# A change to a kernel

A Trainium2 kernel in Tile. Each change is traced through the code before it is run; then its result is given, and at the end why.

## The inputs

From the reference program:

~~~python
kernel_name = 'mk_seq_preln_d1_jaxref_r8_71c02e'
~~~

The reference program's inputs, by name, type and shape:

~~~text
L0_attn_x: float32 [2, 1024, 256]
L0_attn_q_kernel: float32 [256, 256]
L0_attn_k_kernel: float32 [256, 64]
L0_attn_v_kernel: float32 [256, 64]
L0_attn_out_kernel: float32 [256, 256]
L0_ffn_gate_w: float32 [60, 256]
L0_ffn_shared_gate_w: float32 [1, 256]
L0_ffn_w13: float32 [60, 352, 256]
L0_ffn_w2: float32 [60, 256, 176]
L0_ffn_se_gate_up_w: float32 [1408, 256]
L0_ffn_se_down_w: float32 [256, 704]
~~~

## The kernel

This version passes the check below.

~~~python
from contextlib import ExitStack
import concourse.bass as bass
import concourse.tile as tile
from concourse import mybir
from concourse.masks import make_identity
from concourse._compat import with_exitstack
F32 = mybir.dt.float32
BF16 = mybir.dt.bfloat16
I32 = mybir.dt.int32
AF = mybir.ActivationFunctionType
ALU = mybir.AluOpType
AX = mybir.AxisListType
PSUM = bass.MemoryType.PSUM
P = 128
B, T, C = 2, 1024, 256
NT = B * T // P
TPB = T // P
NH, NKV, H = 16, 4, 16
G = NH // NKV
CC = C // P
QB = 512
NQ = T // QB
E, I = 60, 176
ISH = 704
NC2 = -(-ISH // P)
TOPK = 4
IB = I - P
W1C = 2 * P + 64 + IB
LN_EPS = 1e-5
RMS_EPS = 1e-6
FB = 512
RB = 4
CAP = 208
SP = CAP // 2
OB = -(-(NT * P - CAP) // P)
EC = E * CAP
SLT, TOK = C, C + TOPK
XR = C + 16
NEWTON = 3
NONE = 1e6
@with_exitstack
def attention_moe_kernel(
    ctx: ExitStack,
    tc: tile.TileContext,
    x: bass.AP,
    wqkv: bass.AP,
    wout: bass.AP,
    wgate: bass.AP,
    wexp: bass.AP,
    ws1: bass.AP,
    ws2: bass.AP,
    rope: bass.AP,
    odd: bass.AP,
    tri: bass.AP,
    out: bass.AP,
):
    nc = tc.nc
    xt = x.flatten_outer_dims().rearrange("(n p) c -> p n c", p=P)
    ot = out.flatten_outer_dims().rearrange("(n p) c -> p n c", p=P)
    def pool(name, bufs, side="left", space=None):
        kw = {"side": side} if space is None else {"space": space}
        s = ExitStack()
        return s.enter_context(tc.tile_pool(name=name, bufs=bufs, reuse_waits="tile", **kw)), s
    const = ctx.enter_context(tc.tile_pool(name="const", bufs=1, side="left"))
    small = ctx.enter_context(tc.tile_pool(name="small", bufs=4, side="left"))
    wpool = ctx.enter_context(tc.tile_pool(name="wpool", bufs=4, side="left"))
    acc = const.tile([P, NT, C], F32, name="acc")
    ident = const.tile([P, P], F32, name="ident")
    wgate_sb = const.tile([P, CC, E + 1], F32, name="wgate_sb")
    dram = ctx.enter_context(tc.tile_pool(name="dram", bufs=1, space=bass.MemoryType.DRAM))
    xg = dram.tile([EC + E * OB * P, XR], F32, name="xg")
    yt = dram.tile([TOPK * NT * P, C], F32, name="yt")
    def row_stats(src, mv, i):
        st = small.tile([P, nc.vector.BN_STATS_DIM], F32, tag="st", name=f"st{i}")
        nc.vector.bn_stats(st, src)
        nc.vector.bn_aggr(mv, st)
    def rsqrt_of(dst, var, eps, n):
        rows = eps if isinstance(eps, tuple) else (eps,)
        dims = [P, n] if len(rows) == 1 else [P, len(rows), n]
        v = small.tile(dims, F32, tag=f"rs_v{len(rows)}", name="rs_v")
        y = small.tile(dims, F32, tag=f"rs_y{len(rows)}", name="rs_y")
        t = small.tile(dims, F32, tag=f"rs_t{len(rows)}", name="rs_t")
        if len(rows) == 1:
            nc.vector.tensor_scalar_add(v, var, eps)
        else:
            for k, f in enumerate(rows):
                nc.vector.tensor_scalar_add(v[:, k, :], var[:, k, :], f)
        nc.vector.tensor_scalar(
            y.bitcast(I32), v.bitcast(I32), -0.5, 1597463007.0, ALU.mult, ALU.add
        )
        for k in range(NEWTON):
            nc.vector.tensor_mul(t, y, y)
            nc.vector.scalar_tensor_tensor(t, t, -0.5, v, ALU.mult, ALU.mult)
            nc.vector.scalar_tensor_tensor(
                dst if k == NEWTON - 1 else y, t, 1.5, y, ALU.add, ALU.mult
            )
    for a, b in ((0, 2), (2, 4), (4, 8), (8, NT)):
        nc.sync.dma_start(acc[:, a:b, :], xt[:, a:b, :])
    make_identity(nc, ident)
    ends_of, ends_s = pool("ends", 1, "right")
    att, att_s = pool("att", 1, "right")
    pj, pj_s = pool("pj", 2, "right")
    wqkv_sb = pj.tile([P, CC, NH * H + 2 * NKV * H], F32, name="wqkv_sb", bufs=1)
    nc.scalar.dma_start(wqkv_sb, wqkv.rearrange("(c p) n -> p c n", p=P))
    rope_sb = pj.tile([P, TPB, 2 * H], F32, name="rope_sb", bufs=1)
    nc.scalar.dma_start(rope_sb, rope)
    odd_sb = const.tile([P, 1], I32, name="odd_sb")
    nc.sync.dma_start(odd_sb, odd)
    wout_sb = ends_of.tile([P, G // 2, C], F32, name="wout_sb")
    nc.sync.dma_start(wout_sb, wout)
    nc.sync.dma_start(wgate_sb, wgate.rearrange("(c p) n -> p c n", p=P))
    tri_sb = const.tile([P, P], F32, name="tri_sb")
    nc.sync.dma_start(tri_sb, tri)
    qpad = [pj.tile([P, G, NKV, 32], F32, name=f"qpad{i}", bufs=1) for i in range(2)]
    kpad = [pj.tile([P, RB, NKV, 32], F32, name=f"kpad{i}", bufs=1) for i in range(2)]
    vaug = att.tile([P, NT, NKV, 3 * H], F32, name="vaug")
    for t in (kpad[0], qpad[0], qpad[1]):
        nc.gpsimd.memset(t, 0.0)
    nc.gpsimd.memset(vaug[:, :, :, H : 2 * H], 1.0)
    nc.gpsimd.memset(kpad[1], 0.0)
    void = pj.tile([SP, 2, XR], F32, name="void", bufs=1)
    nc.gpsimd.memset(void, 0.0)
    nc.gpsimd.memset(void[:, :, TOK : TOK + 1], NONE)
    for e in range(E):
        rows = xg[e * CAP : (e + 1) * CAP, :].rearrange("(t p) c -> p t c", p=SP)
        nc.sync.dma_start(rows, void)
    zero = pj.tile([P, 2, C], F32, name="zero", bufs=1)
    nc.gpsimd.memset(zero, 0.0)
    for i in range(TOPK * NT // 2):
        rows = yt[2 * i * P : 2 * (i + 1) * P, :].rearrange("(t p) c -> p t c", p=P)
        nc.sync.dma_start(rows, zero)
    base = const.tile([P, E], F32, name="base")
    base2 = const.tile([P, E], F32, name="base2")
    base3 = const.tile([P, E], F32, name="base3")
    slotid = const.tile([SP, 2 * E], F32, name="slotid")
    rowno = const.tile([P, OB], F32, name="rowno")
    kplace = const.tile([P, TOPK], F32, name="kplace")
    tokno = const.tile([P, NT], F32, name="tokno")
    for t, pattern, first, by_row in (
        (base, [[CAP, E]], 1, 0),
        (base2, [[OB * P - CAP, E]], EC - CAP, 0),
        (base3, [[OB * P, E]], 1 + EC - CAP, 0),
        (slotid, [[CAP, E], [SP, 2]], 1, 1),
        (rowno, [[P, OB]], CAP, 1),
        (kplace, [[NT * P, TOPK]], 0, 0),
        (tokno, [[P, NT]], 0, 1),
    ):
        nc.gpsimd.iota(
            t,
            pattern,
            base=first,
            channel_multiplier=by_row,
            allow_small_or_imprecise_dtypes=True,
        )
    tri_b = const.tile([P, P], BF16, name="tri_b")
    nc.gpsimd.tensor_copy(tri_b, tri_sb)
    ones_b = const.tile([P, P], BF16, name="ones_b")
    nc.gpsimd.memset(ones_b, 1.0)
    pad = const.tile([P, RB, 8 - TOPK], F32, name="pad")
    for f in range(8 - TOPK):
        nc.gpsimd.memset(pad[:, :, f : f + 1], -1.0 - f)
    took = const.tile([P, NT, E], BF16, name="took")
    before = const.tile([P, NT + 1, E], BF16, name="before")
    nc.gpsimd.memset(before[:, 0, :], 0.0)
    mv2 = const.tile([P, NT, 2], F32, name="mv2")
    rstd2 = const.tile([P, NT], F32, name="rstd2")
    sg = const.tile([P, NT], F32, name="sg")
    wk = const.tile([P, NT, TOPK], F32, name="wk")
    idx = const.tile([P, NT, TOPK], I32, name="idx")
    cnt = const.tile([P, E], F32, name="cnt")
    nblk = const.tile([1, E + 1], I32, name="nblk")
    mv = const.tile([P, NT, 2], F32, name="mv")
    rstd = const.tile([P, NT], F32, name="rstd")
    ss = const.tile([P, 2, NT], F32, name="ss")
    rqk = const.tile([P, 2, NT], F32, name="rqk")
    qk0, qk0_s = pool("qk0", 1, "left")
    qT = [(qk0, att)[b].tile([P, G, T], F32, name=f"qT{b}") for b in range(B)]
    kT = [(qk0, att)[b].tile([P, T], F32, name=f"kT{b}") for b in range(B)]
    ps_misc, ps_misc_s = pool("ps_misc", 1, space=PSUM)
    ps_sc, ps_sc_s = pool("ps_sc", 3, space=PSUM)
    ps_av, ps_av_s = pool("ps_av", 1, space=PSUM)
    def bank(n, name):
        return ps_misc.tile([P, n], F32, tag="misc", name=name)
    def any_bank(n, name):
        return ps_sc.tile([P, 2 * QB], F32, tag="sc", name=name)[:, 0:n]
    def project(tiles, bank, first):
        copy = nc.scalar.copy if first else nc.vector.tensor_copy
        of = slice(tiles[0], tiles[-1] + 1)
        set_ = tiles[0] // RB
        b, c0 = tiles[0] // TPB, tiles[0] % TPB * P
        hh = H // 2
        turns = ((0, hh, H), (hh, 0, H + hh))
        for k, i in enumerate(tiles):
            row_stats(acc[:, i, :], mv[:, i, :], i)
            if k % 2 and not first:
                yield
        rsqrt_of(rstd[:, of], mv[:, of, 1], LN_EPS, RB)
        if not first:
            yield
        xn, xnT = {}, {}
        for k, i in enumerate(tiles):
            xn[i] = pj.tile([P, C], F32, tag="xn", bufs=RB, name=f"xn{i}")
            nc.vector.tensor_scalar(
                xn[i], acc[:, i, :], mv[:, i, 0:1], rstd[:, i : i + 1], ALU.subtract, ALU.mult
            )
        yield
        for k in range(0, RB, 2):
            tp = bank(2 * CC * P, f"xtp{tiles[k]}").rearrange("p (t c n) -> p t c n", t=2, c=CC)
            for t in range(2):
                for c in range(CC):
                    nc.tensor.transpose(
                        tp[:, t, c, :], xn[tiles[k + t]][:, c * P : (c + 1) * P], ident
                    )
            both = pj.tile([P, 2, CC, P], F32, tag="xnT", name=f"xnT{tiles[k]}")
            copy(both, tp)
            for t in range(2):
                xnT[tiles[k + t]] = both[:, t]
            yield
        rope_of = rope_sb[:, tiles[0] % TPB : tiles[0] % TPB + RB, :]
        u = pj.tile([P, RB, G + 1, NKV, H], F32, tag="u", name=f"u{set_}")
        t2 = pj.tile([P, RB, NH, H], F32, tag="t2", name=f"t2_{set_}")
        def heads(k):
            return u[:, k, 0:G].rearrange("p j g h -> p (j g) h")
        def cos(k, n):
            return rope_of[:, k, None, 0:H].to_broadcast([P, n, H])
        def turn(k):
            q1 = pj.tile([P, NH, H], F32, tag="q1", name=f"q1_{tiles[k]}")
            nc.vector.tensor_tensor(q1, heads(k), cos(k, NH), ALU.mult)
            nc.vector.tensor_add(t2[:, k], q1, t2[:, k])
        for k, i in enumerate(tiles):
            pq = bank(384, f"pq{i}")
            for c in range(CC):
                nc.tensor.matmul(
                    pq, lhsT=xnT[i][:, c, :], rhs=wqkv_sb[:, c, :], start=c == 0, stop=c == CC - 1
                )
            nc.vector.tensor_copy(u[:, k].rearrange("p j g h -> p (j g h)"), pq[:, 0:320])
            nc.vector.tensor_copy(
                vaug[:, i].rearrange("p g (w h) -> p g w h", w=3)[:, :, 0:3:2, :],
                pq[:, 320:384]
                .rearrange("p (g w h) -> p g w h", g=NKV, w=1)
                .to_broadcast([P, NKV, 2, H]),
            )
            for s, (part, f) in enumerate(
                ((u[:, k, 0:G], 1.0 / (NH * H)), (u[:, k, G], 0.25))
            ):
                sq = pj.tile([P, G, NKV, H], F32, tag="sq", bufs=1, name=f"sq{i}_{s}")
                sq = sq if s == 0 else sq[:, 0]
                if first:
                    nc.scalar.activation(
                        sq, part, AF.Square, scale=f**0.5, accum_out=ss[:, s, i : i + 1]
                    )
                else:
                    nc.vector.scalar_tensor_tensor(
                        sq, part, f, part, ALU.mult, ALU.mult, accum_out=ss[:, s, i : i + 1]
                    )
            for to, fr, s0 in turns:
                nc.gpsimd.tensor_tensor(
                    t2[:, k, :, to : to + hh],
                    heads(k)[:, :, fr : fr + hh],
                    rope_of[:, k, None, s0 : s0 + hh].to_broadcast([P, NH, hh]),
                    ALU.mult,
                )
            if first and k:
                turn(k - 1)
            yield
        k1 = pj.tile([P, RB, NKV, H], F32, tag="k1", bufs=1, name=f"k1_{set_}")
        k2 = pj.tile([P, RB, NKV, H], F32, tag="k2", bufs=1, name=f"k2_{set_}")
        nc.vector.tensor_tensor(
            k1, u[:, :, G], rope_of[:, :, None, 0:H].to_broadcast([P, RB, NKV, H]), ALU.mult
        )
        for to, fr, s0 in turns:
            nc.vector.tensor_tensor(
                k2[:, :, :, to : to + hh],
                u[:, :, G, :, fr : fr + hh],
                rope_of[:, :, None, s0 : s0 + hh].to_broadcast([P, RB, NKV, hh]),
                ALU.mult,
            )
        nc.vector.tensor_add(kpad[set_ % 2][:, :, :, 0:H], k1, k2)
        if first:
            turn(RB - 1)
        tp = bank(RB * P, f"ktp{set_}").rearrange("p (t n) -> p t n", t=RB)
        for k in range(RB):
            nc.tensor.transpose(
                tp[:, k, :], kpad[set_ % 2][:, k].rearrange("p g h -> p (g h)"), ident
            )
        copy(kT[b][:, c0 : c0 + RB * P], tp.rearrange("p t n -> p (t n)"))
        rsqrt_of(rqk[:, :, of], ss[:, :, of], (RMS_EPS, H * RMS_EPS), RB)
        yield
        def queries(k):
            i = tiles[k]
            rq = rqk[:, 0, i : i + 1]
            to = qpad[i % 2][:, :, :, 0:H].rearrange("p j g h -> p (j g) h")
            if first:
                nc.vector.tensor_scalar_mul(to, t2[:, k], rq)
                return
            q1 = pj.tile([P, NH, H], F32, tag="q1", name=f"q1_{i}")
            nc.vector.scalar_tensor_tensor(q1, heads(k), rq, cos(k, NH), ALU.mult, ALU.mult)
            nc.vector.scalar_tensor_tensor(to, t2[:, k], rq, q1, ALU.mult, ALU.add)
        queries(0)
        if not first:
            yield
        for k, i in enumerate(tiles):
            tp = bank(G * P, f"qtp{i}").rearrange("p (j n) -> p j n", j=G)
            for j in range(G):
                nc.tensor.transpose(
                    tp[:, j, :], qpad[i % 2][:, j].rearrange("p g h -> p (g h)"), ident
                )
            copy(qT[b][:, :, c0 + k * P : c0 + (k + 1) * P], tp)
            if k + 1 < RB:
                queries(k + 1)
                yield
    def scores(b, qb, jp, jj, s):
        t0, s0, j = qb * QB, s * P, 2 * jp + jj
        scs = []
        for half in range(2):
            sc = ps_sc.tile([P, 2, QB], F32, tag="sc", name="sc")
            scs.append(sc)
            for gg in range(2):
                r = 32 * (2 * half + gg)
                nc.tensor.matmul(
                    sc[:, gg, :],
                    lhsT=kT[b][r : r + 32, s0 : s0 + P],
                    rhs=qT[b][r : r + 32, j, t0 : t0 + QB],
                    start=True,
                    stop=True,
                )
        es = []
        i = b * TPB + s
        for sc in scs:
            ex = att.tile([P, 2, QB], F32, tag="ex", bufs=4, name="ex")
            nc.scalar.activation(ex, sc, AF.Exp, scale=rqk[:, 1, i : i + 1])
            es.append(ex)
        return es
    SWAP = [(m + H) % 32 for m in range(32)]
    slow = []
    later = []
    num = den = None
    def group_end(av, encT, jp, jj):
        nonlocal num, den
        if jj == 0:
            num = ends_of.tile([P, QB], F32, tag="num", bufs=2, name="num")
            den = ends_of.tile([P, QB], F32, tag="den", bufs=2, name="den")
            nc.vector.tensor_copy(num, av)
            slow.append(lambda d=den, n=num: nc.vector.stream_shuffle(d, n, SWAP))
            return
        while slow:
            slow.pop(0)()
        n, d = num, den
        den2 = ends_of.tile([P, QB], F32, tag="den2", bufs=1, name="den2")
        nc.vector.copy_predicated(n, odd_sb.to_broadcast([P, QB]), av)
        nc.vector.stream_shuffle(den2, av, SWAP)
        slow.append(lambda: nc.vector.copy_predicated(d, odd_sb.to_broadcast([P, QB]), den2))
        for c in range(0, QB, P):
            slow.append(lambda c=c: nc.vector.reciprocal(d[:, c : c + P], d[:, c : c + P]))
        slow.append(lambda: nc.vector.tensor_mul(encT[:, jp, :], n, d))
    def out_step(i, t, encT):
        def step():
            po = bank(2 * C, f"po{i}").rearrange("p (t c) -> p t c", t=2)
            for k in range(2):
                for jp in range(G // 2):
                    nc.tensor.matmul(
                        po[:, k, :],
                        lhsT=encT[:, jp, (t + k) * P : (t + k + 1) * P],
                        rhs=wout_sb[:, jp, :],
                        start=jp == 0,
                        stop=jp == G // 2 - 1,
                    )
            nc.vector.tensor_add(acc[:, i : i + 2, :], po, acc[:, i : i + 2, :])
        return step
    scatters = []
    def route(n, tiles, gap, copy):
        nt = len(tiles)
        of_n = slice(tiles[0], tiles[-1] + 1)
        def rtile(tag, width):
            return rw.tile([P, RB, width], F32, tag=tag, name=f"{tag}{n}")[:, 0:nt, :]
        for k, i in enumerate(tiles):
            row_stats(acc[:, i, :], mv2[:, i, :], i)
            if k % 2:
                yield
        rsqrt_of(rstd2[:, of_n], mv2[:, of_n, 1], LN_EPS, nt)
        yield
        for i in tiles:
            nc.vector.tensor_scalar(
                xs[:, i, 0:C],
                acc[:, i, :],
                mv2[:, i, 0:1],
                rstd2[:, i : i + 1],
                ALU.subtract,
                ALU.mult,
            )
        nc.gpsimd.tensor_copy(xs[:, of_n, TOK], tokno[:, of_n])
        yield
        lg = rtile("lg", E + 1)
        for k in range(0, nt, 2):
            tp = bank(2 * CC * P, f"tp2_{tiles[k]}").rearrange("p (c t n) -> p c t n", c=CC, t=2)
            for t in range(2):
                for c in range(CC):
                    nc.tensor.transpose(
                        tp[:, c, t, :], xs[:, tiles[k + t], c * P : (c + 1) * P], ident
                    )
            copy(
                x2T[:, :, tiles[k] * P : (tiles[k] + 2) * P],
                tp.rearrange("p c t n -> p c (t n)"),
            )
            yield
        lp = bank(nt * 64, f"lg{n}").rearrange("p (t e) -> p t e", t=nt)
        for t, i in enumerate(tiles):
            for c in range(CC):
                nc.tensor.matmul(
                    lp[:, t, 0 : E + 1],
                    lhsT=x2T[:, c, i * P : (i + 1) * P],
                    rhs=wgate_sb[:, c, :],
                    start=c == 0,
                    stop=c == CC - 1,
                )
        nc.vector.tensor_copy(lg, lp[:, :, 0 : E + 1])
        nmx = small.tile([P, RB], F32, tag="nmx", name=f"nmx{n}")[:, 0:nt]
        nc.vector.tensor_reduce(nmx, lg[:, :, 0:E], AX.X, ALU.max)
        ex = rtile("rex", E)
        nc.vector.tensor_tensor(
            ex, lg[:, :, 0:E], nmx[:, :, None].to_broadcast([P, nt, E]), ALU.subtract
        )
        nc.scalar.activation(ex, ex, AF.Exp)
        nc.scalar.activation(sg[:, of_n], lg[:, :, E], AF.Exp, scale=-1.0)
        nc.vector.tensor_scalar_add(sg[:, of_n], sg[:, of_n], 1.0)
        nc.vector.reciprocal(sg[:, of_n], sg[:, of_n])
        yield
        sm = small.tile([P, RB], F32, tag="sm", name=f"sm{n}")[:, 0:nt]
        nc.vector.tensor_reduce(sm, ex, AX.X, ALU.add)
        nc.vector.reciprocal(sm, sm)
        pr = rtile("pr", E + 4)
        nc.vector.tensor_mul(pr[:, :, 0:E], ex, sm[:, :, None].to_broadcast([P, nt, E]))
        nc.gpsimd.tensor_copy(pr[:, :, E : E + 4], pad[:, 0:nt, :])
        yield
        top = rtile("top", 8)
        for t in range(nt):
            nc.vector.max(top[:, t, :], pr[:, t, 0:E])
        nc.vector.tensor_copy(top[:, :, TOPK:8], pad[:, 0:nt, :])
        yield
        rest = rtile("rest", E + 4)
        for t in range(nt):
            nc.vector.match_replace(rest[:, t, :], top[:, t, :], pr[:, t, :], 0.0)
        cw = rtile("cw", E)
        nc.vector.tensor_sub(cw, pr[:, :, 0:E], rest[:, :, 0:E])
        mk = rtile("mk", E)
        nc.vector.tensor_single_scalar(mk, cw, 0.0, ALU.is_gt)
        nc.vector.tensor_copy(took[:, of_n, :], mk)
        for i in tiles:
            nc.gpsimd.tensor_add(before[:, i + 1, :], before[:, i, :], took[:, i, :])
        for _ in range(gap):
            yield
        yield
        pos = bank(nt * 64, f"pos{n}").rearrange("p (t e) -> p t e", t=nt)
        for t, i in enumerate(tiles):
            nc.tensor.matmul(
                pos[:, t, 0:E], lhsT=tri_b, rhs=took[:, i, :], start=True, stop=False
            )
            nc.tensor.matmul(
                pos[:, t, 0:E], lhsT=ones_b, rhs=before[:, i, :], start=False, stop=True
            )
        slot = rtile("slot", E)
        nc.vector.tensor_tensor(
            slot, pos[:, :, 0:E], base[:, None, :].to_broadcast([P, nt, E]), ALU.add
        )
        more = rtile("more", E)
        nc.vector.scalar_tensor_tensor(
            more,
            pos[:, :, 0:E],
            CAP - 0.5,
            base2[:, None, :].to_broadcast([P, nt, E]),
            ALU.is_gt,
            ALU.mult,
        )
        nc.vector.tensor_add(slot, slot, more)
        nc.vector.tensor_mul(slot, slot, mk)
        if copy is nc.vector.tensor_copy:
            yield
        at = rtile("at", 8)
        for t, i in enumerate(tiles):
            nc.vector.max(at[:, t, :], slot[:, t, :])
        a4 = at[:, :, 0:TOPK]
        none = rtile("none", TOPK)
        nc.vector.tensor_scalar(none, a4, 0.0, NONE, ALU.is_equal, ALU.mult)
        nc.vector.scalar_tensor_tensor(idx[:, of_n, :], a4, -1.0, none, ALU.add, ALU.add)
        nc.vector.tensor_copy(xs[:, of_n, SLT : SLT + TOPK], a4)
        for i in tiles:
            for k in range(TOPK):
                s = nc.gpsimd.indirect_dma_start(
                    out=xg[:, :],
                    out_offset=bass.IndirectOffsetOnAxis(ap=idx[:, i, k : k + 1], axis=0),
                    in_=xs[:, i, :],
                    in_offset=None,
                    bounds_check=EC + E * OB * P - 1,
                    oob_is_err=False,
                )
                if scatters:
                    tc.declare_no_dep(s.ins, group="scatter", reason="rows of their own")
                tc.add_to_no_dep_group("scatter", s.ins)
                scatters.append(s)
        def weigh(t, i):
            hit = rw.tile([P, E], F32, tag="hit", name=f"hit{n}")
            for k in range(TOPK):
                nc.vector.scalar_tensor_tensor(
                    hit,
                    slot[:, t, :],
                    at[:, t, k : k + 1],
                    cw[:, t, :],
                    ALU.is_equal,
                    ALU.mult,
                    accum_out=wk[:, i, k : k + 1],
                )
        for t, i in enumerate(tiles):
            later.append(lambda t=t, i=i: weigh(t, i))
    def count():
        tot = bank(E, "tot")
        nc.tensor.matmul(tot, lhsT=ones_b, rhs=before[:, NT, :], start=True, stop=True)
        nc.vector.tensor_copy(cnt, tot)
        more = rw.tile([1, E, OB], F32, name="more_b", bufs=1)
        nc.vector.tensor_tensor(
            more,
            cnt[0:1, :, None].to_broadcast([1, E, OB]),
            rowno[0:1, None, :].to_broadcast([1, E, OB]),
            ALU.is_gt,
        )
        over = rw.tile([1, E + 1], F32, name="over", bufs=1)
        nc.vector.tensor_reduce(over[:, 0:E], more, AX.X, ALU.add)
        nc.vector.tensor_reduce(over[:, E : E + 1], over[:, 0:E], AX.X, ALU.max)
        nc.vector.tensor_copy(nblk, over)
    added = []
    def shared(blocks, sw, ps_sg, ps_so):
        def ups(n, hs):
            for m in range(NC2):
                last = m == NC2 - 1
                ps = []
                for part in range(1 if last else 2):
                    p = ps_sg.tile([P, FB], F32, tag=f"sg{part}", name=f"sg{n}_{m}_{part}")
                    c0 = (2 * m + part) * P
                    for c in range(CC):
                        nc.tensor.matmul(
                            p,
                            lhsT=ws1_sb[:, c, c0 : c0 + P],
                            rhs=x2T[:, c, n * FB : (n + 1) * FB],
                            start=c == 0,
                            stop=c == CC - 1,
                        )
                    ps.append(p)
                    if part == 0:
                        r = 64 if last else P
                        nc.scalar.activation(hs[0:r, m, :], p[0:r, :], AF.Silu)
                    if last or part == 1:
                        nc.vector.tensor_mul(
                            hs[0:r, m, :], hs[0:r, m, :], p[64:P, :] if last else p
                        )
                    yield
        def downs(n, hs):
            for t in range(FB // P):
                i = n * (FB // P) + t
                po = ps_so.tile([P, C], F32, tag="so", name=f"so{i}")
                for m in range(NC2):
                    nc.tensor.matmul(
                        po,
                        lhsT=hs[:, m, t * P : (t + 1) * P],
                        rhs=ws2_sb[:, m, :],
                        start=m == 0,
                        stop=m == NC2 - 1,
                    )
                added.append(
                    nc.vector.scalar_tensor_tensor(
                        acc[:, i, :], po, sg[:, i : i + 1], acc[:, i, :], ALU.mult, ALU.add
                    )
                )
                yield
        ahead = None
        for n in blocks:
            hs = sw.tile([P, NC2, FB], F32, tag="hs", name=f"hs{n}")
            nc.gpsimd.memset(hs[64:P, NC2 - 1, :], 0.0)
            yield from ups(n, hs)
            if ahead is not None:
                yield from downs(*ahead)
            ahead = (n, hs)
        yield from downs(*ahead)
    def up(xT, w, h, n, ps_gu, name):
        ab = ps_gu.tile([P, 2, P * 2], F32, tag="gua", name=f"gua{name}")
        ps = {"ga": ab[:, 0, :], "ua": ab[:, 1, :]}
        ps["gub"] = ps_gu.tile([P, P * 2], F32, tag="gub", name=f"gub{name}")
        for part, c0, m in (("ga", 0, P), ("ua", P, P), ("gub", 2 * P, 64 + IB)):
            for c in range(CC):
                nc.tensor.matmul(
                    ps[part][0:m, 0:n],
                    lhsT=w[:, c * W1C + c0 : c * W1C + c0 + m],
                    rhs=xT[:, c, 0:n],
                    start=c == 0,
                    stop=c == CC - 1,
                )
        nc.scalar.activation(h[:, 0, 0:n], ps["ga"][:, 0:n], AF.Silu)
        nc.vector.tensor_mul(h[:, 0, 0:n], h[:, 0, 0:n], ps["ua"][:, 0:n])
        nc.scalar.activation(h[0:IB, 1, 0:n], ps["gub"][64 : 64 + IB, 0:n], AF.Silu)
        nc.vector.tensor_mul(h[0:IB, 1, 0:n], h[0:IB, 1, 0:n], ps["gub"][0:IB, 0:n])
    scattered = []
    def send_back(y, at):
        s = nc.gpsimd.indirect_dma_start(
            out=yt[:, :],
            out_offset=bass.IndirectOffsetOnAxis(ap=at, axis=0),
            in_=y,
            in_offset=None,
            bounds_check=TOPK * NT * P - 1,
            oob_is_err=False,
        )
        if scattered:
            tc.declare_no_dep(s.ins, group="back", reason="rows of their own")
        tc.add_to_no_dep_group("back", s.ins)
        scattered.append(s)
    def place(dst, rows, me):
        n = rows.shape[0]
        k0 = small.tile([n, 1], F32, tag="k0", name="k0")
        hit = small.tile([n, TOPK], F32, tag="wh", name="wh")
        nc.vector.scalar_tensor_tensor(
            hit, rows[:, SLT : SLT + TOPK], me, kplace[0:n, :], ALU.is_equal, ALU.mult,
            accum_out=k0,
        )
        nc.vector.tensor_add(dst, k0, rows[:, TOK : TOK + 1])
    order = [
        (b, qb, jp, jj, s)
        for b in range(B)
        for qb in range(NQ)
        for jp in range(G // 2)
        for jj in range(2)
        for s in range(TPB)
    ]
    with tc.manual_schedule(engines={mybir.EngineType.PE}), ExitStack() as both:
        both.enter_context(
            tc.manual_schedule(engines={mybir.EngineType.Activation, mybir.EngineType.DVE})
        )
        def warm(n):
            to = bank(P, "warm")
            for _ in range(n):
                nc.tensor.matmul(to, lhsT=ident, rhs=ident, start=True, stop=True)
        warm(24)
        early = project(range(RB), any_bank, True)
        late = project(range(RB, TPB), bank, False)
        for _ in range(3):
            next(early)
        for _ in range(2):
            next(late)
        for _ in range(RB):
            next(early)
        warm(8)
        next(early)
        warm(12)
        for _ in early:
            pass
        R = len(order)
        RQ = R // (B * NQ)
        behind = [(0, late)]
        for k in (2, 3):
            behind.append((0, project(range(k * RB, (k + 1) * RB), bank, False)))
        ends = []
        def fill(r):
            if ends and ends[0][0] <= r:
                ends.pop(0)[1]()
                return
            while behind and behind[0][0] <= r:
                try:
                    next(behind[0][1])
                    return
                except StopIteration:
                    behind.pop(0)
        encT = av = None
        ahead = scores(*order[0])
        for _ in range(2):
            next(late)
        for r, (b, qb, jp, jj, s) in enumerate(order):
            if r == R // B:
                for _, steps in behind:
                    assert next(steps, R) == R
                behind.clear()
                pj_s.close()
                qk0_s.close()
                fc, fc_s = pool("fc", 1, "left")
                xs = fc.tile([P, NT, XR], F32, name="xs")
                nc.gpsimd.memset(xs[:, :, C:XR], 0.0)
                x2T = fc.tile([P, CC, NT * P], F32, name="x2T")
                ws1_sb = fc.tile([P, CC, 2 * ISH], F32, name="ws1_sb")
                nc.sync.dma_start(ws1_sb, ws1.rearrange("(c p) n -> p c n", p=P))
                ws2_sb = fc.tile([P, NC2, C], F32, name="ws2_sb")
                nc.sync.dma_start(ws2_sb, ws2.rearrange("(c p) n -> p c n", p=P))
                rw, rw_s = pool("rw", 2, "left")
                for n in range(B * NQ - 1):
                    tiles = range(n * RB, (n + 1) * RB)
                    behind.append(
                        ((n + 1) * RQ + 8, route(n, tiles, 3, nc.vector.tensor_copy))
                    )
            es = ahead
            if r + 1 < R:
                ahead = scores(*order[r + 1])
            fill(r)
            if jp == 0 and jj == 0 and s == 0:
                encT = ends_of.tile(
                    [P, G // 2, QB], F32, tag="encT", bufs=1, name=f"encT{b}_{qb}"
                )
            if s == 0:
                av = ps_av.tile([P, QB], F32, tag="av", name=f"av{b}_{qb}_{jp}_{jj}")
            for g in range(NKV):
                nc.tensor.matmul(
                    av[32 * g : 32 * g + 32, :],
                    lhsT=vaug[:, b * TPB + s, g, H * jj : H * jj + 32],
                    rhs=es[g // 2][:, g % 2, :],
                    start=s == 0,
                    stop=s == TPB - 1,
                )
            for _ in range((1, 1, 2)[r] if r < 3 else 0):
                fill(r)
            if s == TPB - 1:
                group_end(av, encT, jp, jj)
                if jp == 1 and jj == 1:
                    for t in range(0, QB // P, 2):
                        i = (b * T + qb * QB) // P + t
                        ends.append((r + (9 if r + 1 < R else 5), out_step(i, t, encT)))
            elif slow or later:
                (slow or later).pop(0)()
        for piece in slow + later:
            piece()
        slow.clear()
        later.clear()
        both.close()
        ps_av_s.close()
        ps_sc_s.close()
        att_s.close()
        ps_m2, ps_m2_s = pool("ps_m2", 1, space=PSUM)
        turns = [0]
        def bank(n, name):
            turns[0] += 1
            of = (ps_misc, ps_m2)[turns[0] % 2]
            return of.tile([P, n], F32, tag="misc", name=name)
        sw, sw_s = pool("sw", 2, "left")
        ps_sg, ps_sg_s = pool("ps_sg", 2, space=PSUM)
        ps_so, ps_so_s = pool("ps_so", 2, space=PSUM)
        h = RB // 2
        rest = [
            route(NT // RB - 1 + k, range(NT - RB + k * h, NT - RB + (k + 1) * h), 3, nc.scalar.copy)
            for k in range(2)
        ]
        for _, steps in behind:
            for _ in steps:
                pass
        blocks = range(NT * P // FB)
        half = len(blocks) // 2
        went = 0
        for r, _ in enumerate(shared(blocks[:half], sw, ps_sg, ps_so)):
            for _ in range(2 if r >= 3 else 1):
                if ends:
                    fill(R + r)
                elif r >= 5:
                    next(rest[went % 2], None)
                    went += 1
        assert not ends
        for steps in rest:
            for _ in steps:
                pass
        for piece in later:
            piece()
        count()
        for s in (ps_so_s, ps_sg_s, ps_m2_s, ps_misc_s, sw_s, rw_s, ends_s):
            s.close()
        eh, eh_s = pool("eh", 1, "right")
        hbuf = [eh.tile([P, 2, CAP], F32, name=f"hbuf{i}") for i in range(3)]
        for h in hbuf:
            nc.gpsimd.memset(h, 0.0)
        ew, ew_s = pool("ework", 4, "right")
        ps_x, ps_x_s = pool("ps_x", 2, space=PSUM)
        ps_gu, ps_gu_s = pool("ps_gu", 2, space=PSUM)
        ps_y, ps_y_s = pool("ps_y", 2, space=PSUM)
        def fetch(e):
            w = wpool.tile([P, CC * W1C + 2 * C], F32, tag="w", name=f"w{e}")
            nc.sync.dma_start(w, wexp[e])
            xe = ew.tile([SP, 2, XR], F32, tag="xe", name=f"xe{e}")
            nc.sync.dma_start(
                xe, xg[e * CAP : (e + 1) * CAP, :].rearrange("(t p) c -> p t c", p=SP)
            )
            return w, xe
        def turned(e, xe):
            tp = ps_x.tile([P, CC, CAP], F32, tag="tpe", name=f"tpe{e}")
            for t in range(2):
                for c in range(CC):
                    nc.tensor.transpose(
                        tp[:, c, t * SP : (t + 1) * SP],
                        xe[:, t, c * P : (c + 1) * P],
                        ident[0:SP, 0:SP],
                    )
            xT = ew.tile([P, CC, CAP], F32, tag="xT", name=f"xT{e}")
            nc.vector.tensor_copy(xT, tp)
            return xT
        def second(e, w, h, xe):
            dst = ew.tile([SP, 2], I32, tag="dst", name=f"dst{e}")
            for t in range(2):
                place(dst[:, t : t + 1], xe[:, t, :], slotid[:, 2 * e + t : 2 * e + t + 1])
            po = ps_y.tile([SP, 2, C], F32, tag="ye", name=f"ye{e}")
            ys = ew.tile([SP, 2, C], F32, tag="ys", name=f"ys{e}")
            for t in range(2):
                for k in range(2):
                    nc.tensor.matmul(
                        po[:, t, :],
                        lhsT=h[:, k, t * SP : (t + 1) * SP],
                        rhs=w[:, CC * W1C + k * C : CC * W1C + (k + 1) * C],
                        start=k == 0,
                        stop=k == 1,
                    )
            nc.scalar.copy(ys, po)
            for t in range(2):
                send_back(ys[:, t, :], dst[:, t : t + 1])
        with tc.manual_schedule(
            engines={mybir.EngineType.Activation, mybir.EngineType.DVE}
        ):
            w, xe = fetch(0)
            with tc.issue_after(added[-1].ins):
                xT = turned(0, xe)
            ahead = None
            for e in range(E):
                h = hbuf[e % 3]
                up(xT, w, h, CAP, ps_gu, f"{e}")
                last = (e, w, h, xe)
                if e + 1 < E:
                    w, xe = fetch(e + 1)
                    xT = turned(e + 1, xe)
                if ahead is not None:
                    second(*ahead)
                ahead = last
            second(*ahead)
    def over_block(e, j, w):
        r0 = nc.snap((e * OB + j) * P)
        xo = ew.tile([P, XR], F32, tag="xo", bufs=1, name="xo")
        nc.sync.dma_start(xo, xg[bass.ds(r0 + EC, P), :])
        ok = small.tile([P, 1], I32, tag="ok", name="ok")
        nc.vector.tensor_tensor(ok, rowno[:, bass.ds(j, 1)], cnt[:, bass.ds(e, 1)], ALU.is_lt)
        xz = ew.tile([P, XR], F32, tag="xz", bufs=1, name="xz")
        nc.gpsimd.memset(xz, 0.0)
        nc.gpsimd.memset(xz[:, TOK : TOK + 1], NONE)
        nc.vector.copy_predicated(xz, ok.to_broadcast([P, XR]), xo)
        me = small.tile([P, 1], F32, tag="me", name="me")
        nc.vector.tensor_add(me, rowno[:, bass.ds(j, 1)], base3[:, bass.ds(e, 1)])
        dst = ew.tile([P, 1], I32, tag="dst", name="dst_o")
        place(dst, xz, me)
        tp = ps_x.tile([P, CC, P], F32, tag="tpe", name="tpe_o")
        for c in range(CC):
            nc.tensor.transpose(tp[:, c, :], xz[:, c * P : (c + 1) * P], ident)
        xT = ew.tile([P, CC, P], F32, tag="xT", name="xT_o")
        nc.scalar.copy(xT, tp)
        h = hbuf[0]
        up(xT, w, h, P, ps_gu, "_o")
        po = ps_y.tile([P, C], F32, tag="ye", name="ye_o")
        for k in range(2):
            nc.tensor.matmul(
                po,
                lhsT=h[:, k, 0:P],
                rhs=w[:, CC * W1C + k * C : CC * W1C + (k + 1) * C],
                start=k == 0,
                stop=k == 1,
            )
        ys = ew.tile([P, C], F32, tag="ys", name="ys_o")
        nc.vector.tensor_copy(ys, po)
        send_back(ys, dst)
    most = nc.values_load(nblk[0:1, E : E + 1], min_val=0, max_val=OB)
    with tc.If(most > 0):
        with tc.For_i(0, E) as e:
            n_e = nc.values_load(nblk[0:1, bass.ds(e, 1)], min_val=0, max_val=OB)
            with tc.If(n_e > 0):
                w = wpool.tile([P, CC * W1C + 2 * C], F32, tag="w", name="w_o")
                nc.sync.dma_start(w, wexp[bass.ds(e, 1)].rearrange("o p c -> p (o c)"))
                with tc.For_i(0, n_e) as j:
                    over_block(e, j, w)
    for s in (ps_y_s, ps_gu_s, ps_x_s, ew_s, eh_s):
        s.close()
    gw, gw_s = pool("gw", 6, "right")
    sw, sw_s = pool("sw2", 2, "right")
    ps_sg, ps_sg_s = pool("ps_sg2", 2, space=PSUM)
    ps_so, ps_so_s = pool("ps_so2", 2, space=PSUM)
    def gather(i):
        got = gw.tile([P, TOPK, C], F32, tag="got", name=f"got{i}")
        rows = yt.rearrange("(k n p) c -> n p k c", k=TOPK, p=P)
        nc.sync.dma_start(got, rows[i])
        for k in range(TOPK):
            nc.vector.scalar_tensor_tensor(
                acc[:, i, :], got[:, k, :], wk[:, i, k : k + 1], acc[:, i, :], ALU.mult, ALU.add
            )
    with tc.manual_schedule(engines={mybir.EngineType.PE, mybir.EngineType.DVE}):
        todo = list(range(NT))
        for r, _ in enumerate(shared(blocks[half:], sw, ps_sg, ps_so)):
            if r >= 4 and todo and r % 3 != 2:
                i = todo.pop(0)
                gather(i)
                if i < TPB and i % 2:
                    nc.scalar.dma_start(ot[:, i - 1 : i + 1, :], acc[:, i - 1 : i + 1, :])
        for i in todo:
            gather(i)
    for i in range(TPB, NT):
        nc.sync.dma_start(ot[:, i, :], acc[:, i, :])
    for s in (ps_so_s, ps_sg_s, sw_s, gw_s, fc_s):
        s.close()
def _laid_out(inputs):
    import numpy as np
    a = {k.split("_", 2)[2]: np.asarray(v) for k, v in inputs.items()}
    w13, w2, se13, se2 = a["w13"], a["w2"], a["se_gate_up_w"], a["se_down_w"]
    gate, up = w13[:, :I].transpose(0, 2, 1), w13[:, I:].transpose(0, 2, 1)
    w1 = np.zeros((E, C, W1C), np.float32)
    w1[:, :, 0:P] = gate[:, :, :P]
    w1[:, :, P : 2 * P] = up[:, :, :P]
    w1[:, :, 2 * P : 2 * P + IB] = up[:, :, P:]
    w1[:, :, 2 * P + 64 :] = gate[:, :, P:]
    wexp = np.zeros((E, P, CC * W1C + 2 * C), np.float32)
    for c in range(CC):
        wexp[:, :, c * W1C : (c + 1) * W1C] = w1[:, c * P : (c + 1) * P]
    w2t = w2.transpose(0, 2, 1)
    wexp[:, :, CC * W1C : CC * W1C + C] = w2t[:, :P]
    wexp[:, :IB, CC * W1C + C :] = w2t[:, P:]
    parts = []
    for m in range(NC2):
        of_m = slice(m * P, min((m + 1) * P, ISH))
        parts += [se13[:ISH][of_m], se13[ISH:][of_m]]
    ws1 = np.concatenate(parts).T
    ws2 = np.zeros((NC2 * P, C), np.float32)
    ws2[:ISH] = se2.T
    fraction = np.arange(0, H, 2, dtype=np.float32) / np.float32(H)
    inv_freq = np.float32(1.0) / np.float32(10000.0) ** fraction
    angle = np.arange(T, dtype=np.float32)[:, None] * inv_freq[None, :]
    sin, cos = np.sin(angle), np.cos(angle)
    rope = np.concatenate([cos, cos, -sin, sin], 1).astype(np.float32)
    q = a["q_kernel"].reshape(C, NKV, G, H).transpose(0, 2, 1, 3).reshape(C, NH * H)
    wout = a["out_kernel"].reshape(NKV, G // 2, 2 * H, C).transpose(0, 2, 1, 3)
    return {
        "x": a["x"],
        "wqkv": np.concatenate([q, a["k_kernel"], a["v_kernel"]], 1),
        "wout": wout.reshape(P, G // 2, C),
        "wgate": np.concatenate([a["gate_w"], a["shared_gate_w"]]).T,
        "wexp": wexp,
        "ws1": ws1,
        "ws2": ws2,
        "rope": rope.reshape(TPB, P, 2 * H).transpose(1, 0, 2),
        "odd": (np.arange(P) // H % 2).astype(np.int32)[:, None],
        "tri": np.triu(np.ones((P, P), np.float32), 1),
    }
def kernel(**inputs):
    import numpy as np
    import concourse.bacc as bacc
    from concourse.bass_utils import run_bass_kernel_spmd
    nc = bacc.Bacc("TRN2", target_bir_lowering=False, num_devices=1)
    arrays, args = {}, []
    for name, a in _laid_out(inputs).items():
        a = np.ascontiguousarray(a)
        arrays[f"in_{name}_dram"] = a
        args.append(
            nc.dram_tensor(
                f"in_{name}_dram", a.shape, mybir.dt.from_np(a.dtype), kind="ExternalInput"
            ).ap()
        )
    args.append(nc.dram_tensor("out_0_dram", (B, T, C), F32, kind="ExternalOutput").ap())
    with tile.TileContext(nc) as tc:
        attention_moe_kernel(tc, *args)
    r = run_bass_kernel_spmd(nc, [arrays], core_ids=[0])
    return r.results[0]["out_0_dram"]
~~~

## The check

Each version is built for the chip and then run in the instruction-level simulator with its race detector on. The run must end, and the outputs must be finite and agree with the reference within bounds. A version can fail by a data race, a semaphore race, a deadlock, NaN or inf, wrong values, a read of memory that it has not written, or a refusal by the build. The simulator fills memory that was never written with NaN and refuses most reads of bytes that still belong to an earlier tile. Tile gives a tile its slot at its first write; tiles of one tag take their slots in the order in which the code first writes them, while other ready work may be reordered; a deadlock over slots is found when the kernel is built.

## Change 1, to the kernel above

~~~diff
--- before.py
+++ after.py
@@ -368,7 +368,7 @@
             nc.vector.tensor_add(acc[:, i : i + 2, :], po, acc[:, i : i + 2, :])
         return step
     scatters = []
-    def route(n, tiles, gap, copy):
+    def route(n, tiles, gap, copy, paced):
         nt = len(tiles)
         of_n = slice(tiles[0], tiles[-1] + 1)
         def rtile(tag, width):
@@ -473,7 +473,7 @@
         )
         nc.vector.tensor_add(slot, slot, more)
         nc.vector.tensor_mul(slot, slot, mk)
-        if copy is nc.vector.tensor_copy:
+        if paced:
             yield
         at = rtile("at", 8)
         for t, i in enumerate(tiles):
@@ -481,13 +481,17 @@
         a4 = at[:, :, 0:TOPK]
         none = rtile("none", TOPK)
         nc.vector.tensor_scalar(none, a4, 0.0, NONE, ALU.is_equal, ALU.mult)
-        nc.vector.scalar_tensor_tensor(idx[:, of_n, :], a4, -1.0, none, ALU.add, ALU.add)
         nc.vector.tensor_copy(xs[:, of_n, SLT : SLT + TOPK], a4)
-        for i in tiles:
-            for k in range(TOPK):
+        def send(t, k, n):
+            i = tiles[t]
+            nc.vector.scalar_tensor_tensor(
+                idx[:, i, k : k + n], a4[:, t, k : k + n], -1.0, none[:, t, k : k + n],
+                ALU.add, ALU.add,
+            )
+            for c in range(k, k + n):
                 s = nc.gpsimd.indirect_dma_start(
                     out=xg[:, :],
-                    out_offset=bass.IndirectOffsetOnAxis(ap=idx[:, i, k : k + 1], axis=0),
+                    out_offset=bass.IndirectOffsetOnAxis(ap=idx[:, i, c : c + 1], axis=0),
                     in_=xs[:, i, :],
                     in_offset=None,
                     bounds_check=EC + E * OB * P - 1,
@@ -497,6 +501,12 @@
                     tc.declare_no_dep(s.ins, group="scatter", reason="rows of their own")
                 tc.add_to_no_dep_group("scatter", s.ins)
                 scatters.append(s)
+        for t in range(nt):
+            if paced:
+                for k in range(TOPK):
+                    later.append(lambda t=t, k=k: send(t, k, 1))
+            else:
+                send(t, 0, TOPK)
         def weigh(t, i):
             hit = rw.tile([P, E], F32, tag="hit", name=f"hit{n}")
             for k in range(TOPK):
@@ -688,7 +698,7 @@
                 for n in range(B * NQ - 1):
                     tiles = range(n * RB, (n + 1) * RB)
                     behind.append(
-                        ((n + 1) * RQ + 8, route(n, tiles, 3, nc.vector.tensor_copy))
+                        ((n + 1) * RQ + 8, route(n, tiles, 3, nc.vector.tensor_copy, True))
                     )
             es = ahead
             if r + 1 < R:
@@ -737,7 +747,7 @@
         ps_so, ps_so_s = pool("ps_so", 2, space=PSUM)
         h = RB // 2
         rest = [
-            route(NT // RB - 1 + k, range(NT - RB + k * h, NT - RB + (k + 1) * h), 3, nc.scalar.copy)
+            route(NT // RB - 1 + k, range(NT - RB + k * h, NT - RB + (k + 1) * h), 3, nc.scalar.copy, False)
             for k in range(2)
         ]
         for _, steps in behind:
~~~

### Trace

1. The hunks in order.
   - The `route` signature gains `paced`.
   - The yield before `at` now tests `paced`, not `copy is nc.vector.tensor_copy`.
   - The single write of `idx[:, of_n, :]` is removed. The `xs` SLT write stays. The scatter loop becomes `send(t, k, n)`, which writes `idx[:, i, k:k+n]` from `a4` and `none` on DVE, then issues n indirect DMAs.
   - For paced routes, 4 tiles x 4 k = 16 `send` lambdas go on `later`, ahead of the 4 `weigh` lambdas. Otherwise `send(t, 0, TOPK)` runs at once.
   - Routes 0 to 2 pass `True`; the two `rest` routes pass `False`. Tags touched by later reads: `at`, `none`, `slot`, `cw` in `rw` (bufs 2).

2. Yield hunk: the loop routes passed `nc.vector.tensor_copy` and now pass `True`; the rest routes passed `nc.scalar.copy` and now pass `False`. The yield count is unchanged in the rest routes.

3. Operands of `send`: `a4[:, t, k:k+n]` is [P, n], `none[:, t, k:k+n]` is [P, n], and `idx[:, i, k:k+n]` is [P, n] in I32. These are slices of the same tensors with the same op and dtypes as before. For n=1 the scatter reads `idx[:, i, k:k+1]`, written just before. For n=4 it reads c = 0..3, all written. All partitions start at 0, so legality is unchanged. The closures bind `t` and `k` by default arguments. The parameter `n` in `send` shadows route's `n` only inside `send`, and `weigh` still sees route's `n`.

4. Does anything overwrite `xs` between the write of SLT and a delayed scatter? `xs[:, i, :]` is written once per tile, by the route that owns it, and i differs between routes. `idx` is likewise one column per tile. Delayed reads see the right bytes, and all sends are drained by `for piece in slow + later` or at once, before the fetch of `xg` is traced. This part is sound.

5. Does a delayed piece outlive a rotating buffer? `rtile` takes `rw.tile(...)` with two slots per tag, so route 2 needs route 0's slot for each tag. Route 0's slot can be released only after all its accessors, and `weigh` reads `slot`, `at` and `cw` while `send` reads `at` and `none`. The distance must therefore be counted.

6. Constants: R = 2*2*2*2*8 = 128 and RQ = 32. At r = 64 `behind` gets routes 0, 1, 2 with thresholds 40, 72, 104. The paced yields of a route are: stats 2, rsqrt 1, xs 1, transposes 2, logits 1, `pr` 1, `top` 1, gap 3, one more, paced 1. That makes 14, hence 15 segments. Segment 10 writes `rest`, `cw`, `mk`; segment 14 writes `slot`; segment 15 writes `at`, `none` and appends to `later`.

7. `fill` runs one segment per r, unless an `ends` item is due. The group finishing at r = 63 puts two items at 72, which take r = 72 and 73.
   - Route 0: segments 1-8 at r = 64..71, 9-14 at 74..79, 15 at r = 80. There `later` gets 16 sends and 4 weighs. After StopIteration the while loop continues, and 72 <= 80, so route 1 runs its segment 1 at r = 80 too.
   - Route 1: segment 15 at r = 94, adding 20 more pieces behind route 0's.
   - Route 2: threshold 104. The items of r = 95 are due at 104 and take r = 104 and 105. Segment 1 falls at r = 106, segment 10 at r = 115, segment 14 at r = 119, segment 15 at r = 120.

8. The drain: `elif slow or later: (slow or later).pop(0)()` gives one piece per r with s != 7, and `slow` goes first. After a jj = 1 group `slow` holds 1 + 4 + 1 = 6 pieces; after jj = 0 it holds 1. Groups with jj = 1 end at r = 79, 95, 111; jj = 0 at 87, 103, 119.
   - r = 80..85 slow, 86 later (1), 88 slow, 89..94 later (7 in all).
   - 96..101 slow, 102 later (8), 104 slow, 105..110 later (14).
   - 112..117 slow, 118 later (15), 120 slow, 121..126 later (21).
   Route 0's pieces 17 to 20, the weighs, therefore run at r = 122..125.

9. Meeting point: route 2 emits `nc.vector.tensor_sub(cw, ...)` at r = 115. By then only 14 pieces have run, all sends of route 0. Route 0's `cw` is still to be read by `weigh` at r = 122..125, and route 1's `cw` by weighs still further back in `later`. Both slots of tag `cw` are held.

10. Can the scheduler move the weigh ahead? Both instructions are on `nc.vector`, and the loop sits under `tc.manual_schedule(engines={... Activation, ... DVE})`, so DVE keeps the traced order. The write of route 2's `cw` needs a slot, the slot needs route 0's weigh, and that weigh stands behind the write on the same engine. The cycle is closed. The same holds for `slot` at r = 119 (weigh at 122) and, at r = 120, for `at` and `none` (sends 16 and later at r = 121 on).

11. Check against the earlier spacing: with only 4 weighs per route, route 0's ran at r = 86, 89, 90, 91, long before r = 115. Route 1's four ran at 102 and 105..107, before the rest routes. The two slots sufficed then; 20 pieces at 7 per 16 trips do not.

12. Could the stale tile be overwritten instead, giving a read of another tile's data? A tile takes its slot at first write only when one is free, and release depends on every accessor, the late weigh included. The first write thus waits rather than overwriting.

13. Remaining places. The no-dep group for scatters is unchanged in declaration, and the rows are distinct slots. In the tail, the `rest` routes have `send` run at once and add only weighs. `hit` is allocated and used within one piece. No further fault is seen there.

14. Weighing: values, operands and ordering of the deferred scatters hold. The slot cycle on `cw` at r = 115 is fixed by the traced DVE order and does not depend on timing. The forecast is a deadlock over slots, to be found when the kernel is built.

Verdict before the run: it deadlocks (chance of passing: 4 in 100).

### Result

The version deadlocked.

~~~text
DeadlockException: Deadlock detected!
Tile w4_4089 (needed by I-4090, InstDMACopy from kernel.py::785) is waiting for a slot of tag 'w' of pool 'wpool' (bufs=4); all of that tag's slots are held by w0_3953, w1_3976, w2_3999, w3_4044.
Tile cw2_3087 (needed by I-3088, InstTensorTensor from kernel.py::444) is waiting for a slot of tag 'cw' of pool 'rw' (bufs=2); all of that tag's slots are held by cw0_2199, cw1_2525.
If the tiles on a line above must be live at the same time, raise bufs= for their tag or give some of them another tag.
  line 966, in kernel: with tile.TileContext(nc) as tc:
~~~

## Trying a fix

Steps 9 and 10 found this: `cw2_3087`, needed by I-3088, is route 2's `cw`; `cw0_2199` and `cw1_2525` are the tiles whose weighs still stand in `later`. The `w4_4089` line is likely the same blockage seen further on. The drain must outpace 20 pieces per route.

~~~diff
--- before.py
+++ after.py
@@ -727,6 +727,8 @@
                         i = (b * T + qb * QB) // P + t
                         ends.append((r + (9 if r + 1 < R else 5), out_step(i, t, encT)))
-            elif slow or later:
-                (slow or later).pop(0)()
+            else:
+                for pieces in (slow, later):
+                    if pieces:
+                        pieces.pop(0)()
         for piece in slow + later:
             piece()
~~~

`later` now loses one piece in each trip with s != 7. Route 0's 20 pieces end at r = 101, before route 2 writes `cw` at r = 115; route 1's end at r = 124. Route 2 leaves 18 for the drain, before the `rest` routes run. No tile grows, and the two lists touch different tiles. The remaining risk is a second fault in the per-column `idx` writes that the deadlock hid. Chance of passing: 92 in 100.

The patched version passed the check.

The run confirms that the patch cures the fault for the check, with no second fault behind it; it was not run on a chip. "The drain must outpace 20 pieces per route" is too strong: route 0's pieces had only to end before r = 115, and they do although route 1 comes 14 trips after route 0. Given up is the limit of one queued piece per trip: `slow` and `later` can now both serve one.

## Why change 1 failed

The deciding rule is that a slot is released only after its tile's last accessor, together with the code's DVE `manual_schedule`: a first write that waits for a slot cannot be passed by the later DVE piece that would release it. The message shows the wait for the slot; the place of the weigh in the DVE order is read from the code.

Before the change, `later` held only weighs, and route 0's ran at r = 86, 89, 90 and 91.

On a chip. The build stops while the instructions are being ordered, so no program exists and nothing reaches a chip.

The trace in hindsight. The forecast was right, and steps 9 and 10 reached the tile the message names. The counts in steps 6 to 9 hold on recounting.

Step 11 is false in "ran at 102 and 105..107": `fill` appends before that trip's pop, so in the kernel before the change the first of route 1's four weighs ran in the very trip that added them.

Step 4 is false in "written once per tile" and "one column per tile": beyond the memset, three instructions write parts of `xs[:, i, :]`, and `idx` has `TOPK` = 4 columns per tile.

Step 10's "keeps the traced order" was inferred from the name `manual_schedule`; the result agrees, and so does the pass of the patched version, where route 0's weighs run at r = 98 to 101. The trace did not foresee the `wpool` line.

To carry over. When work is deferred to a queue drained a piece at a time, count the trip at which the last accessor of each rotating tile runs, and compare it with the trip that first writes the tile `bufs` allocations later on the same in-order engine.
